# A change to a kernel

A Trainium2 kernel in raw Bass. Each change is traced through the code before it is run; then its result is given, and at the end why.

## The inputs

From the reference program:

~~~python
kernel_name = 'mk_vit_tower_cls_d1_tok_img768_r4_b87bd7'
~~~

The reference program's inputs, by name, type and shape:

~~~text
x: float32 [16, 3, 96, 96]
cls_tok: float32 [1, 1, 192]
L0_tok_W: float32 [3840, 192]
L0_tok_b: float32 [192]
L0_tok_gamma: float32 [192]
L0_tok_beta: float32 [192]
L0_attn_w_qkv: float32 [192, 576]
L0_attn_b_qkv: float32 [576]
L0_attn_w_l: float32 [12, 12]
L0_attn_b_l: float32 [12]
L0_attn_w_w: float32 [12, 12]
L0_attn_b_w: float32 [12]
L0_attn_w_proj: float32 [192, 192]
L0_attn_b_proj: float32 [192]
L0_ffn_router_w: float32 [8, 192]
L0_ffn_w1: float32 [8, 512, 192]
L0_ffn_w2: float32 [8, 192, 512]
~~~

## The kernel

This version passes the check below. Parts that the changes do not touch are left out, as marked.

~~~python
from contextlib import ExitStack
import concourse.bass as bass
from concourse import mybir
F32 = mybir.dt.float32
U32 = mybir.dt.uint32
I32 = mybir.dt.int32
ALU = mybir.AluOpType
ACT = mybir.ActivationFunctionType
AX = mybir.AxisListType
P = 128
IMAGES = 16
SIDE = 96
PATCH = 16
GRID = SIDE // PATCH
TOK = GRID * GRID + 1
T = IMAGES * TOK
TILES = -(-T // P)
TP = TILES * P
TAIL = T - (TILES - 1) * P
C = 192
HC = C // 2
HEADS = 12
DH = C // HEADS
SCALE = DH ** -0.5
EXPERTS = 8
INNER = 512
IC = INNER // P
TOPK = 2
FIXED = EXPERTS
SLOTS = (TOPK * T - EXPERTS) // P + EXPERTS
LOOSE = SLOTS - FIXED
LATE = 3
SENT = SLOTS - LATE
GATHERED = 2
REGION = TILES * P
SPARE = EXPERTS * REGION
NOID = 4 * TILES * P
NOROW = SPARE + 2 * P
FILL = 7
FAR = 1 << 13
WIN = PATCH + 2
KIN = 3 * WIN * WIN
KC = -(-(KIN + 1) // P)
SHIFTS = 5
LEAD = 2
CHUNK_ORDER = tuple(range(KC))
def window_places():
    places = []
    for ch in range(3):
        for y in range(WIN):
            for x in range(WIN):
                hits = [(s, y - dy, x - dx) for s, (dy, dx) in enumerate(OFFSETS)
                        if 0 <= y - dy < PATCH and 0 <= x - dx < PATCH]
                places.append((ch, y, x, hits))
    return sorted(places, key=lambda p: -len(p[3]))
OFFSETS = ((1, 1), (2, 2), (2, 0), (0, 2), (0, 0))
PLACES = window_places()
PLANES = tuple(max(len(p[3]) for p in PLACES[P * k:P * k + P]) for k in range(KC))
CHUNK_W = tuple(n * C + LEAD * P for n in PLANES)
CHUNK_AT = tuple(sum(CHUNK_W[:k]) for k in range(KC + 1))
PAIRS = IMAGES // 2
GM = HEADS * TOK
GQ = HEADS // 3
CHK = 3 * TOK
EPS = 1e-5
STEP = 0.1
QH = 310
CW = C + 1
CR = C + EXPERTS
RING = 4
VWS = 3
PART = 2
EMB_BANKS = (0, 1, 2, 3, 3)
TILE_AFTER = {((P * (i + 1) - 1) // TOK if i < TILES - 1 else IMAGES - 1) // 2: i for i in range(TILES)}
def build(nc, patches, pixels, gamma, base, ident, w_in, mix_l, bias_l, mix_w, bias_w,
          w_out, w_out_t, router, consts, tokens, w1, w2, out):
    with ExitStack() as ctx:
        def sb(name, shape, dt=F32):
            return ctx.enter_context(nc.sbuf_tensor(name, shape, dt))
        def sem(name):
            return ctx.enter_context(nc.semaphore(name))
        ps = ctx.enter_context(nc.psum_tensor("ps", [P, 8, 512], F32))
        early = sb("early", [P, 2 * IMAGES * GM])
        chunk = [early[:, CHUNK_AT[k]:CHUNK_AT[k + 1]] for k in range(KC)]
        ks = early[:, :].rearrange("p (c b n) -> p c b n", c=2, b=IMAGES)
        taken = [0]
        def part(size):
            taken[0] += size
            assert taken[0] <= 2 * IMAGES * GM
            return early[:, taken[0] - size:taken[0]]
        yg = part(TILES * TOPK * C).rearrange("p (i k n) -> p i k n", i=TILES, k=TOPK)
        xg = part(SLOTS * CW).rearrange("p (s n) -> p s n", s=SLOTS)
        xgt = part(3 * 2 * P).rearrange("p (b c t) -> p b c t", b=3, c=2)
        ht = part(2 * INNER).rearrange("p (b i t) -> p b i t", b=2, i=IC)
        place_in = part(LATE * TP).rearrange("p (l t) -> p l t", l=LATE)
        yo = part(4 * C).rearrange("p (b n) -> p b n", b=4)
        xrows = nc.dram_tensor("xrows", (NOROW, CW), F32, kind="Internal").ap()
        vrows = nc.dram_tensor("vrows", (T, C), F32, kind="Internal").ap()
        shares = nc.dram_tensor("shares", (TOPK * TP, 1), F32, kind="Internal").ap()
        yrows = nc.dram_tensor("yrows", (TOPK * TP, C), F32, kind="Internal").ap()
        gam = sb("gam", [P, C])
        bas = sb("bas", [P, TILES, C])
        half = sb("half", [P, 1])
        ve = sb("ve", [P, 3 * TILES])
        mu = sb("mu", [P, TILES, 2])
        re = sb("re", [P, TILES])
        idn = sb("idn", [P, P])
        wqkv = sb("wqkv", [P, 2, 3 * C + EXPERTS])
        wl = sb("wl", [HC, 2, HEADS])
        wm = sb("wm", [CHK, GQ, C])
        bw = sb("bw", [HC, 2])
        wo = sb("wo", [P, 2, CR])
        rw = sb("rw", [HC, 2, EXPERTS])
        con = sb("con", [P, CONSTS[-1]])
        cuts = [con[:, a:z] for a, z in zip((0,) + CONSTS, CONSTS)]
        earlier_token = cuts[0]
        steps = cuts[1].rearrange("p (e i) -> p e i", e=EXPERTS)
        upto_expert = cuts[2].rearrange("p (e f) -> p e f", e=EXPERTS)
        place_no, first_row, region, iot = cuts[3:7]
        ids = cuts[7].rearrange("p (i k o) -> p i k o", i=TILES, o=1)
        zero = sb("zero", [P, FILL, CW])
        xid = sb("xid", [P, TILES, TOPK, CW])
        sid = sb("sid", [P, SLOTS], U32)
        row_token = sb("row_token", [P, LATE])
        row_share = sb("row_share", [P, LATE])
        w1r = sb("w1r", [P, RING, 2, INNER])
        ring2 = sb("ring2", [P, RING * IC * C])
        w2r = ring2[:, :].rearrange("p (b i n) -> p b i n", b=RING, i=IC)
        later = ring2[:, :].rearrange("p (i k t) -> p i k t", i=TILES - LEAD, k=KC)
        ones = sb("ones", [P, P])
        wsum = sb("wsum", [P, KC, C])
        wls = sb("wls", [HC, 2, HEADS])
        h = sb("h", [P, TILES, C])
        xn = sb("xn", [P, TILES, C])
        xnt = sb("xnt", [P, 2, TP])
        vn = sb("vn", [P, TILES, CR])
        numbers = wsum[:, :, :].rearrange("p k n -> p (k n)")[:, 0:TP + GATHERED * P]
        token_no = numbers[:, 0:TP]
        place_nos = numbers[:, TP:].rearrange("p (e n) -> p e n", e=GATHERED)
        taking = sb("taking", [P, TILES, GATHERED, P])
        wot = taking[0:HC, 0:2, :, :]
        v3 = sb("v3", [CHK, IMAGES, C])
        qk = sb("qk", [P, 4, TP])
        ot = sb("ot", [P, 2, TP])
        st = sb("st", [P, TILES, 6])
        mv = sb("mv", [P, TILES, 2])
        rs = sb("rs", [P, TILES])
        r2s = sb("r2s", [P, TILES])
        nb = sb("nb", [P, TILES])
        nm = sb("nm", [P, TILES])
        spread = sb("spread", [P, TILES])
        raw = sb("raw", [P, TILES, EXPERTS])
        xsum = sb("xsum", [HC + 1, 2, IMAGES])
        vb = sb("vb", [HC, 2, IMAGES])
        prob = sb("prob", [P, 2, GM])
        mx = sb("mx", [P, 2, HEADS])
        sm = sb("sm", [P, 2, HEADS])
        pt = sb("pt", [P, 2, GQ, P])
        on = sb("on", [P, C])
# ... lines 160 to 168 left out
        before = sb("before", [P, TILES, EXPERTS])
# ... lines 170 to 195 left out
        ld_bl = sem("ld_bl")
# ... lines 197 to 199 left out
        ones_set = sem("ones_set")
# ... lines 201 to 203 left out
        score_pads_set = sem("score_pads_set")
        mix_pads_set = sem("mix_pads_set")
        wide_pads_set = sem("wide_pads_set")
        w_summed = sem("w_summed")
# ... lines 208 to 221 left out
        qk_ready = sem("qk_ready")
        ks_pair = sem("ks_pair")
# ... lines 224 to 227 left out
        ks_act = sem("ks_act")
# ... lines 229 to 297 left out
        def _(sp):
            for k in CHUNK_ORDER:
                if k == KC // 2:
                    sp.dma_start(gam[:, :], gamma).then_inc(ld_gam, 16)
                    sp.dma_start(rw[:, :, :], router).then_inc(ld_rw, 16)
                sp.dma_start(chunk[k], patches[P * CHUNK_AT[k]:P * CHUNK_AT[k + 1]].rearrange("(p n) -> p n", p=P)).then_inc(ld_c[k], 16)
            def pixels_in(i):
                sp.dma_start(later[:, i - LEAD, :, :].rearrange("p k t -> p (k t)"), pixels[i - LEAD]).then_inc(ld_p[i], 16)
# ... lines 306 to 309 left out
            for lo, hi in ((0, HC), (HC, HC + 1)):
                sp.dma_start(wqkv[lo:hi, :, 0:3 * C], w_in[lo:hi]).then_inc(ld_qkv, 16)
            pixels_in(3)
            sp.dma_start(wl[:, :, :], mix_l).then_inc(ld_mix, 16)
            for lo, hi in ((0, HC), (HC, CHK)):
                sp.dma_start(wm[lo:hi, :, :], mix_w[lo:hi]).then_inc(ld_wm, 16)
            sp.dma_start(bw[:, :], bias_w).then_inc(ld_wm, 16)
            pixels_in(4)
            sp.wait_ge(out_pad_set, 1)
            for lo, hi in ((0, HC), (HC, HC + 1)):
                sp.dma_start(wo[lo:hi, :, 0:C], w_out[lo:hi]).then_inc(ld_rt, 16)
            sp.dma_start(wot, w_out_t).then_inc(ld_rt, 16)
            sp.dma_start(con[:, :], consts).then_inc(ld_rt, 16)
            for i in range(TILES):
# ... lines 324 to 329 left out
                for r in range(3):
                    for lo, hi in ((0, 32), (32, TOK)):
                        sp.dma_start(v3[TOK * r + lo:TOK * r + hi, a:z, :], keys[lo:hi]).then_inc(v_back[i], 16)
                if i == 2:
                    sp.wait_ge(zero_set, 2)
                    sp.dma_start(xrows.rearrange("(p a s) n -> p a (s n)", p=P, s=FILL),
                                 zero[:, :, :].rearrange("p s n -> p (s n)").unsqueeze(1).to_broadcast([P, NOROW // (P * FILL), FILL * CW])).then_inc(cleared, 16)
                if i == 3:
                    sp.dma_start(yrows.rearrange("(s p) n -> p s n", p=P),
                                 zero[:, 0, 0:C].unsqueeze(1).to_broadcast([P, TOPK * TILES, C])).then_inc(cleared, 16)
            sp.wait_ge(tok_done, TILES)
            sp.dma_start(numbers, tokens).then_inc(ld_no, 16)
# ... lines 342 to 354 left out
            def rows_in(t):
                if t < FIXED:
                    sp.dma_start(xg[:, t, :], xrows[REGION * t:REGION * t + P, :]).then_inc(ld_g[t], 16)
                else:
                    row = nc.sync.value_load(rown[0:1, t - FIXED:t - FIXED + 1], min_val=0, max_val=SPARE)
                    sp.dma_start(xg[:, t, :], xrows[bass.ds(row, P), :]).then_inc(ld_g[t], 16)
# ... lines 361 to 384 left out
        def _(pool):
            nc.gpsimd.memset(ones[:, :], 1.0).then_inc(ones_set, 1)
            pool.wait_ge(ones_set, 1)
            nc.gpsimd.memset(wqkv[HC:P, :, :], 0.0).then_inc(in_pad_set, 1)
            pool.wait_ge(in_pad_set, 1)
            nc.gpsimd.memset(zero[:, :, 0:C], 0.0).then_inc(zero_set, 1)
# ... lines 391 to 394 left out
            def root(n, var, to, eps_sem, signal, count):
                nc.gpsimd.tensor_scalar(ve[:, n:n + 1], var, EPS, None, ALU.add).then_inc(eps_sem, 1)
                pool.wait_ge(eps_sem, count)
                nc.gpsimd.tensor_tensor(to, ve[:, n:n + 1], half[:, :], ALU.pow).then_inc(signal, 1)
            def first_norm(i):
                n = SPREADS.index((0, i)) + 1
                pool.wait_ge(spread_ready, n)
                root(n - 1, mu[:, i, 1:2], re[:, i:i + 1], eps_in, rs_ready, n)
            def second_norm(i):
                n = SPREADS.index((1, i)) + 1
                pool.wait_ge(spread_ready, n)
                root(n - 1, mv[:, i, 1:2], rs[:, i:i + 1], eps_in, rs_ready, n)
# ... lines 407 to 412 left out
            def values_here(j):
                pool.wait_ge(v_back[min(i for i in range(TILES) if WHOLE[i + 1] >= 2 * j + 2)], 96)
                if j >= VWS:
                    pool.wait_ge(pv_done, j - VWS + 1)
            def values_mixed(j, a):
                for q in range(0, GQ, PART):
                    nc.gpsimd.tensor_tensor(
                        vw[0:CHK, j % VWS, a, q:q + PART, :], v3[:, 2 * j + a, :].unsqueeze(1).to_broadcast([CHK, PART, C]),
                        wm[:, q:q + PART, :], ALU.mult).then_inc(vw_set, 1)
            def root2(i):
                pool.wait_ge(spread2_ready, i + 1)
                root(2 * TILES + i, mv[:, i, 1:2], r2s[:, i:i + 1], eps2_in, rs2_ready, i + 1)
            def scatter(i, choices=range(TOPK)):
                n = P if i < TILES - 1 else TAIL
                pool.wait_ge(idx_ready, i + 1)
                for k in choices:
                    pool.wait_ge(row_made if k else x2_ready, i + 1)
                    nc.gpsimd.indirect_dma_start(
                        out=xrows, out_offset=bass.IndirectOffsetOnAxis(ap=sidx[0:n, k, i:i + 1], axis=0),
                        in_=xid[0:n, i, k, :], in_offset=None, bounds_check=SPARE - 1, oob_is_err=False).then_inc(scattered, 16)
# ... lines 433 to 447 left out
            def share_out(i):
                pool.wait_ge(oh_set, i + 1)
                nc.gpsimd.tensor_tensor(om[:, i, :], oh[:, 0, i, :], oh[:, 1, i, :], ALU.add).then_inc(m_ready, 1)
                pool.wait_ge(m_ready, i + 1)
                nc.gpsimd.tensor_tensor(before[:, i + 1, :], before[:, i, :] if i else region, om[:, i, :], ALU.add).then_inc(before_set, 1)
            second_norm(TILES - 1)
            pool.wait_ge(ld_rt, 64)
# ... lines 455 to 484 left out
            def slot_ids(t):
                pool.wait_ge(ld_g[t], 16)
                nc.gpsimd.tensor_copy(sid[:, t:t + 1], xg[:, t, C:CW]).then_inc(sid_ready, 1)
            def row_shares(t):
                pool.wait_ge(sid_ready, t + 1)
                pool.wait_ge(wk_out, 16)
                pool.wait_ge(share_set, 1)
                nc.gpsimd.indirect_dma_start(
                    out=row_share[:, t - SENT:t - SENT + 1], out_offset=None, in_=shares,
                    in_offset=bass.IndirectOffsetOnAxis(ap=sid[:, t:t + 1], axis=0),
                    bounds_check=TOPK * TP - 1, oob_is_err=False).then_inc(share_in[t - SENT], 16)
            slot_ids(0)
            slot_ids(1)
            for t in range(SENT):
                slot_ids(t + 2)
                pool.wait_ge(sid_ready, t + 1)
                pool.wait_ge(y_ready, t + 1)
                nc.gpsimd.indirect_dma_start(
                    out=yrows, out_offset=bass.IndirectOffsetOnAxis(ap=sid[:, t:t + 1], axis=0),
                    in_=yo[:, t % 4, :], in_offset=None, bounds_check=TOPK * TP - 1, oob_is_err=False).then_inc(y_out[t % 4], 16)
                if t >= SENT - 2:
                    row_shares(t + 2)
            slot_ids(SLOTS - 1)
            row_shares(SLOTS - 1)
            for b in range(4):
                pool.wait_ge(y_out[b], 16 * len(range(b, SENT, 4)))
        @block.scalar
        def _(act):
            nc.scalar.preload_act_table_set("natural_log_exp_and_others")
            act.wait_ge(ones_set, 1)
            def clear(to, signal):
                one = ones[HC:P, 0:1]
                for d in range(len(to.shape) - 2):
                    one = one.unsqueeze(1)
                nc.scalar.activation(to, one.to_broadcast(list(to.shape)), ACT.Copy, scale=0.0).then_inc(signal, 1)
            clear(wo[HC:P, :, :], out_pad_set)
            clear(qk[HC:P, 0:2, :], score_pads_set)
            act.wait_ge(score_pads_set, 1)
            nc.scalar.activation(qk[HC:HC + 1, 0, :], ones[HC:HC + 1, 0:1].to_broadcast([1, TP]), ACT.Copy).then_inc(score_pads_set, 1)
            clear(early[HC:P, CHUNK_AT[-1]:], score_pads_set)
            clear(pt[HC:P, :, :, :], mix_pads_set)
            for b in range(VWS):
                clear(vw[HC:P, b, :, :, :], mix_pads_set)
            act.wait_ge(tok_done, LEAD)
            act.wait_ge(w_summed, KC)
            nc.scalar.dma_start(ks[HC:HC + 1, 0, :, :].rearrange("p b n -> p (b n)"), bias_l).then_inc(ld_bl, 16)
            for b in range(RING - 1):
                clear(w1r[HC:P, b, :, :], wide_pads_set)
            def normal_t(i):
                act.wait_ge(xnt_ps, i + 1)
                nc.scalar.activation(xnt[0:HC, :, P * i:P * i + P], ps[0:HC, 5, 0:2 * P].rearrange("p (c t) -> p c t", c=2),
                                     ACT.Copy).then_inc(xnt_ready, 1)
            def values_out(i):
                act.wait_ge(vn_ps, i + 1)
                nc.scalar.activation(vn[:, i, :], ps[:, 7, 0:CR], ACT.Copy).then_inc(vn_ready, 1)
            def queries_keys_out(i):
                act.wait_ge(qk_ps, i + 1)
                nc.scalar.activation(qk[0:HC, :, P * i:P * i + P], ps[0:HC, 6, :].rearrange("p (n t) -> p n t", n=4),
                                     ACT.Copy).then_inc(qk_ready, 1)
            def scale_keys(c, g, a, z):
                nc.scalar.activation(
                    ks[0:HC, c, a:z, g * TOK:(g + 1) * TOK], qk[0:HC, 2 + c, a * TOK:z * TOK].rearrange("p (b m) -> p b m", m=TOK),
                    ACT.Copy, scale=wls[:, c, g:g + 1]).then_inc(ks_act, 1)
            def normal(i):
                act.wait_ge(spread2_ready, i + 1)
                nc.scalar.activation(nm[:, i:i + 1], mv[:, i, 0:1], ACT.Copy, scale=-1.0).then_inc(nm_ready, 1)
                act.wait_ge(rs2_ready, i + 1)
                act.wait_ge(nm_ready, i + 1)
                nc.scalar.activation(nb[:, i:i + 1], nm[:, i:i + 1], ACT.Copy, scale=r2s[:, i:i + 1]).then_inc(nb_ready, 1)
                act.wait_ge(nb_ready, i + 1)
                nc.scalar.activation(xid[:, i, 0, 0:C], h[:, i, :], ACT.Identity, bias=nb[:, i:i + 1], scale=r2s[:, i:i + 1]).then_inc(x2_ready, 1)
                nc.scalar.activation(xid[:, i, 1, 0:C], h[:, i, :], ACT.Identity, bias=nb[:, i:i + 1], scale=r2s[:, i:i + 1]).then_inc(row_made, 1)
            def expo(j):
                act.wait_ge(sub_done, j + 1)
                nc.scalar.activation(prob[:, j % 2, :], prob[:, j % 2, :], ACT.Exp).then_inc(exp_done, 1)
            def natural(j):
                act.wait_ge(pv_done, j + 1)
                if j >= 1:
                    act.wait_ge(ot_ps, j)
                nc.scalar.activation(on[:, :], ps[:, 2, 0:C], ACT.Copy).then_inc(oh_ready, 1)
            def turned(j):
                act.wait_ge(pt_ps, j + 1)
                if j >= 2:
                    act.wait_ge(pv_done, j - 1)
                nc.scalar.activation(pt[0:CHK, j % 2, :, :], ps[0:CHK, 4 + j % 2, :].rearrange("p (c n) -> p c n", c=GQ),
                                     ACT.Copy).then_inc(pt_done, 1)
            def scale_some(lo, hi, c, a, z):
                for g in range(lo, hi):
                    scale_keys(c, g, a, z)
            normal_t(0)
# ... lines 575 to 577 left out
            queries_keys_out(1)
            act.wait_ge(wl_scaled, 1)
            act.wait_ge(qk_ready, 2)
            scale_some(0, 6, 1, *PAIR_2)
            values_out(1)
# ... lines 583 to 587 left out
            queries_keys_out(2)
            act.wait_ge(qk_ready, 3)
            scale_some(0, 4, 0, *GROUP_B)
            values_out(2)
# ... lines 592 to 596 left out
            for j in range(1, PAIRS):
# ... lines 598 to 600 left out
                if j == 3:
                    act.wait_ge(qk_ready, TILES)
                    scale_some(0, 8, 1, *GROUP_C)
                if j == 4:
# ... lines 605 to 625 left out
            normal(4)
            act.wait_ge(lg_ready, 1)
            nc.scalar.activation(pr[:, :, :], lg[:, :, :], ACT.Exp).then_inc(ex_ready, 1)
            act.wait_ge(gather_ps, 1)
            nc.scalar.activation(xgt[0:HC, 0:GATHERED, 1, :], ps[0:HC, 1, 0:GATHERED * P].rearrange("p (s t) -> p s t", s=GATHERED),
                                 ACT.Copy).then_inc(taken_ready, 1)
            act.wait_ge(half_set, 1)
            nc.scalar.activation(warm[:, :], half[:, :], ACT.Silu)
            for s in range(SLOTS + 1):
                if s == GATHERED + 1:
                    act.wait_ge(wk_ready, 1)
                    nc.scalar.dma_start(shares.rearrange("(k p i) o -> p k (i o)", k=TOPK, p=P), wk[:, :, :]).then_inc(wk_out, 16)
                if s < SLOTS:
                    act.wait_ge(hid_ps, s + 1)
                    nc.scalar.activation(ht[:, s % 2, :, :], ps[:, s % 2, :].rearrange("p (i t) -> p i t", i=IC), ACT.Silu).then_inc(hid_ready, 1)
                if s >= 1:
                    act.wait_ge(y_ps, s)
                    if s >= 5:
                        act.wait_ge(y_out[(s - 1) % 4], 16 * ((s - 1) // 4))
                    if s - 1 < SENT:
                        nc.scalar.activation(yo[:, (s - 1) % 4, :], ps[:, 4 + (s - 1) % 2, 0:C], ACT.Copy).then_inc(y_ready, 1)
                    else:
                        l = s - 1 - SENT
                        act.wait_ge(share_in[l], 16)
                        nc.scalar.activation(yo[:, (s - 1) % 4, :], ps[:, 4 + (s - 1) % 2, 0:C], ACT.Copy,
                                             scale=row_share[:, l:l + 1]).then_inc(y_ready, 1)
            for i in range(1, TILES, 2):
                act.wait_ge(late_done, i + 1)
                nc.scalar.dma_start(out[P * i:P * i + P, :], h[:, i, :]).then_inc(stored, 16)
        @block.vector
        def _(dve):
            count = [0]
            def link(ins):
                count[0] += 1
                ins.then_inc(dchain, 1)
                dve.wait_ge(dchain, count[0])
            nc.vector.memset(xnt[HC:P, :, :], 1.0).then_inc(pads_set, 1)
            nc.vector.memset(ot[HC:P, :, :], 1.0).then_inc(pads_set, 1)
            nc.vector.memset(ot[0:HC, :, T:TP], 0.0).then_inc(pads_set, 1)
            for k in CHUNK_ORDER:
                dve.wait_ge(ld_c[k], 16)
# ... lines 667 to 670 left out
                    n -= m
                nc.vector.tensor_tensor(wsum[:, k, :], chunk[k][:, 0:C], chunk[k][:, C:2 * C], ALU.add).then_inc(w_summed, 1)
            def first(i):
                dve.wait_ge(tok_done, i + 1)
                link(nc.vector.bn_stats(st[:, i, :], ps[:, EMB_BANKS[i], 0:C]))
                nc.vector.bn_aggr(mu[:, i, :], st[:, i, :]).then_inc(spread_ready, 1)
                dve.wait_ge(spread_ready, SPREADS.index((0, i)) + 1)
                nc.vector.scalar_tensor_tensor(out=h[:, i, :], in0=ps[:, EMB_BANKS[i], 0:C], scalar=mu[:, i, 0:1], in1=gam[:, :],
                                               op0=ALU.subtract, op1=ALU.mult).then_inc(emb_read, 1)
            def second(i):
                dve.wait_ge(emb_read, i + 1)
                dve.wait_ge(rs_ready, SPREADS.index((0, i)) + 1)
                link(nc.vector.scalar_tensor_tensor(out=h[:, i, :], in0=h[:, i, :], scalar=re[:, i:i + 1], in1=bas[:, i, :],
                                                    op0=ALU.mult, op1=ALU.add))
                link(nc.vector.bn_stats(st[:, i, :], h[:, i, :]))
                nc.vector.bn_aggr(mv[:, i, :], st[:, i, :]).then_inc(spread_ready, 1)
            def third(i):
                dve.wait_ge(rs_ready, SPREADS.index((1, i)) + 1)
                nc.vector.tensor_scalar(xn[:, i, :], h[:, i, :], mv[:, i, 0:1], rs[:, i:i + 1],
                                        ALU.subtract, ALU.mult).then_inc(xn_ready, 1)
            def keys(j, c):
                dve.wait_ge(qk_ready, (74 * j + 73) // P + 1)
                nc.vector.tensor_tensor(
                    ks[0:HC, c, 2 * j:2 * j + 2, :].rearrange("p a (g m) -> p a g m", g=HEADS),
                    qk[0:HC, 2 + c, 2 * j * TOK:2 * (j + 1) * TOK].rearrange("p (a m) -> p a m", a=2).unsqueeze(2).to_broadcast([HC, 2, HEADS, TOK]),
                    wls[:, c, :].unsqueeze(1).unsqueeze(3).to_broadcast([HC, 2, HEADS, TOK]), ALU.mult).then_inc(ks_pair, 1)
            def value_sums(n):
                a, z = VSUM[n]
                dve.wait_ge(xnt_ready, (z * TOK - 1) // P + 1)
                for c in range(2):
                    rows = HC + 1 - c
                    nc.vector.reduce_sum(xsum[0:rows, c, a:z], xnt[0:rows, c, a * TOK:z * TOK].rearrange("p (b m) -> p b m", m=TOK), AX.X).then_inc(xs_ready, 1)
            def value_bias(n):
                a, z = VSUM[n]
                dve.wait_ge(vs_ps, n + 1)
                for c in range(2):
                    nc.vector.tensor_scalar(vb[:, c, a:z], ps[0:HC, 3, VS_AT + c * IMAGES + a:VS_AT + c * IMAGES + z], bw[:, c:c + 1], None, ALU.mult).then_inc(vb_ready, 1)
            dve.wait_ge(w_summed, KC)
            dve.wait_ge(ld_gam, 16)
            first(0)
            first(1)
            dve.wait_ge(ld_bas, 16)
            second(0)
            second(1)
            third(0)
            first(2)
            third(1)
            dve.wait_ge(ld_mix, 16)
            nc.vector.tensor_scalar(wls[:, :, :], wl[:, :, :], SCALE, None, ALU.mult).then_inc(wl_scaled, 1)
            dve.wait_ge(rw_ps, 1)
            nc.vector.scalar_tensor_tensor(out=wqkv[0:HC, :, 3 * C:], in0=ps[0:HC, 7, 0:EXPERTS].unsqueeze(1).to_broadcast([HC, 2, EXPERTS]),
                                           scalar=-1.0 / C, in1=rw[:, :, :], op0=ALU.mult, op1=ALU.add).then_inc(rw_ready, 1)
            second(2)
            third(2)
# ... lines 725 to 728 left out
            def soft_a(j):
                b = j % 2
                dve.wait_ge(s_done, j + 1)
                sc = ps[:, b, 0:GM].rearrange("p (g m) -> p g m", g=HEADS)
                link(nc.vector.reduce_max(mx[:, b, :], sc, AX.X))
                if j >= 2:
                    dve.wait_ge(pt_ps, j - 1)
                nc.vector.tensor_tensor(prob[:, b, :].rearrange("p (g m) -> p g m", g=HEADS), sc,
                                        mx[:, b, :].unsqueeze(2).to_broadcast([P, HEADS, TOK]), ALU.subtract).then_inc(sub_done, 1)
            def soft_b(j):
                b = j % 2
                dve.wait_ge(exp_done, j + 1)
                pb = prob[:, b, :].rearrange("p (g m) -> p g m", g=HEADS)
                link(nc.vector.reduce_sum(sm[:, b, :], pb, AX.X))
                shares = ps[:, b, GM:GM + HEADS]
                link(nc.vector.reciprocal(shares, sm[:, b, :]))
                nc.vector.tensor_tensor(pb, pb, shares.unsqueeze(2).to_broadcast([P, HEADS, TOK]), ALU.mult).then_inc(p_done, 1)
            def router_seen():
                dve.wait_ge(vs_ps, 1)
                dve.wait_ge(out_pad_set, 1)
                nc.vector.tensor_copy(wo[:, :, C:], ps[:, 3, WO_AT:WO_AT + 2 * EXPERTS].rearrange("p (c e) -> p c e", c=2)).then_inc(wo_ready, 1)
            def heads_out(j):
                dve.wait_ge(ot_ps, j + 1)
                dve.wait_ge(vb_ready, 2 if 2 * j + 2 <= VSUM[0][1] else 4)
                nc.vector.tensor_tensor(
                    ot[0:HC, :, 2 * j * TOK:2 * (j + 1) * TOK].rearrange("p c (a t) -> p c a t", a=2),
                    ps[0:HC, 6, 0:2 * P].rearrange("p (c a t) -> p c a t", c=2, a=2)[:, :, :, 0:TOK],
                    vb[:, :, 2 * j:2 * j + 2].unsqueeze(3).to_broadcast([HC, 2, 2, TOK]), ALU.add).then_inc(ot_done, 1)
            def norm2a(i):
                dve.wait_ge(pj_done, i + 1)
                nc.vector.tensor_tensor(h[:, i, :], h[:, i, :], ps[:, OUT_BANKS[i], 0:C], ALU.add).then_inc(h1_ready, 1)
                dve.wait_ge(h1_ready, i + 1)
                link(nc.vector.bn_stats(st[:, i, :], h[:, i, :]))
                nc.vector.bn_aggr(mv[:, i, :], st[:, i, :]).then_inc(spread2_ready, 1)
            def score(i):
                dve.wait_ge(pj_done, i + 1)
                dve.wait_ge(vn_ready, i + 1)
                nc.vector.scalar_tensor_tensor(out=raw[:, i, :], in0=ps[:, OUT_BANKS[i], C:CR], scalar=rs[:, i:i + 1], in1=vn[:, i, C:CR],
                                               op0=ALU.mult, op1=ALU.add).then_inc(raw_read, 1)
            def choose(i):
                dve.wait_ge(raw_read, i + 1)
                link(nc.vector.max(top[:, i, :], raw[:, i, :]))
                nc.vector.max_index(tid[:, i, :], top[:, i, :], raw[:, i, :]).then_inc(tid_ready, 1)
                dve.wait_ge(tid_ready, i + 1)
                nc.vector.tensor_tensor(oh[:, :, i, :], iot.unsqueeze(1).to_broadcast([P, TOPK, EXPERTS]),
                                        tid[:, i, 0:TOPK].unsqueeze(2).to_broadcast([P, TOPK, EXPERTS]), ALU.is_equal).then_inc(oh_set, 1)
            def counted(i):
                dve.wait_ge(oh_set, i + 1)
                dve.wait_ge(m_ready, i)
                nc.vector.tensor_tensor(om[:, i, :], oh[:, 0, i, :], oh[:, 1, i, :], ALU.add).then_inc(m_ready, 1)
                if i < TILES - 1:
                    dve.wait_ge(m_ready, i + 1)
                    dve.wait_ge(before_set, i)
                    nc.vector.tensor_tensor(before[:, i + 1, :], before[:, i, :], om[:, i, :], ALU.add).then_inc(before_set, 1)
            def place(i):
                dve.wait_ge(rank_ps, i + 1)
                nc.vector.tensor_tensor(
                    s4[:, :, i, :], oh[:, :, i, :],
                    ps[:, RANK_BANKS[i], RANK_AT[i]:RANK_AT[i] + EXPERTS].unsqueeze(1).to_broadcast([P, TOPK, EXPERTS]), ALU.mult).then_inc(rank_read, 1)
            def take(i):
                if i == 0:
                    dve.wait_ge(ld_no, 16)
                    dve.wait_ge(wo_ready, 1)
                dve.wait_ge(rank_ps, i + 1)
                nc.vector.tensor_tensor(
                    taking[:, i, :, :], place_nos,
                    ps[:, RANK_BANKS[i], RANK_AT[i]:RANK_AT[i] + GATHERED].unsqueeze(2).to_broadcast([P, GATHERED, P]),
                    ALU.is_equal).then_inc(taking_set, 1)
            def row_numbers(i):
                dve.wait_ge(rank_read, i + 1)
                link(nc.vector.reduce_sum(sl[:, :, i], s4[:, :, i, :], AX.X))
                nc.vector.tensor_copy(sidx[:, :, i], sl[:, :, i]).then_inc(idx_ready, 1)
# ... lines 801 to 881 left out
            nc.vector.tensor_tensor(lg[:, :, :], lg[:, :, :], spread[:, :].unsqueeze(2).to_broadcast([P, TILES, EXPERTS]),
                                    ALU.mult).then_inc(lg_ready, 1)
            dve.wait_ge(gather_ps, 1)
            nc.vector.tensor_copy(xgt[0:HC, 0:GATHERED, 0, :], ps[0:HC, 0, 0:GATHERED * P].rearrange("p (s t) -> p s t", s=GATHERED)).then_inc(taken_ready, 1)
# ... lines 886 to 888 left out
            nc.vector.tensor_tensor(pr[:, :, :], pr[:, :, :], r2[:, :].unsqueeze(2).to_broadcast([P, TILES, EXPERTS]),
                                    ALU.mult).then_inc(pr_ready, 1)
            dve.wait_ge(counts_ps, 1)
            link(nc.vector.tensor_tensor(over[:, :, :], ps[:, 6, 0:EXPERTS].unsqueeze(2).to_broadcast([P, EXPERTS, TILES - 1]),
# ... lines 893 to 920 left out
            def late_places(s):
                l = s - SENT
                dve.wait_ge(ld_g[s], 16)
                link(nc.vector.tensor_scalar(row_token[:, l:l + 1], xg[:, s, C:CW], float(TP), -float(TP), ALU.is_ge, ALU.mult))
                link(nc.vector.tensor_tensor(row_token[:, l:l + 1], row_token[:, l:l + 1], xg[:, s, C:CW], ALU.add))
                nc.vector.tensor_scalar(place_in[:, l, :], token_no, row_token[:, l:l + 1], None, ALU.is_equal).then_inc(place_set, 1)
            def late_share(i):
                rows = P if i < TILES - 1 else TAIL
                dve.wait_ge(late_ps, i + 1)
                dve.wait_ge(routed, ROUTED.index((i, 1)) + 1)
                nc.vector.tensor_tensor(h[0:rows, i, :], h[0:rows, i, :], ps[0:rows, LATE_BANKS[i], 0:C], ALU.add).then_inc(late_done, 1)
            def routed_share(i, k):
                n = ROUTED.index((i, k))
                if k == 0:
                    dve.wait_ge(back[i], 16)
                    dve.wait_ge(wk_ready, 1)
                    dve.wait_ge(row_made, i + 1)
                else:
                    dve.wait_ge(routed, ROUTED.index((i, 0)) + 1)
                rows = P if i < TILES - 1 else TAIL
                nc.vector.scalar_tensor_tensor(out=h[0:rows, i, :], in0=yg[0:rows, i, k, :], scalar=wk[0:rows, k, i:i + 1],
                                               in1=h[0:rows, i, :], op0=ALU.mult, op1=ALU.add).then_inc(routed, 1)
            weights()
            for s in range(GATHERED, SLOTS):
# ... lines 945 to 953 left out
        def _(pe):
# ... lines 955 to 962 left out
            def embed(i, some=CHUNK_ORDER):
                pe.wait_ge(ld_p[i], 16)
                if i == 4:
                    pe.wait_ge(emb_read, 4)
                for k in some:
                    m = nc.tensor.matmul(ps[:, EMB_BANKS[i], 0:C], later[:, i - LEAD, k, :], wsum[:, k, :],
                                         start=(k == CHUNK_ORDER[0]), stop=(k == CHUNK_ORDER[-1]))
                if some[-1] == CHUNK_ORDER[-1]:
                    m.then_inc(tok_done, 1)
            def turn_normal(i):
                pe.wait_ge(xn_ready, i + 1)
                if i >= 1:
                    pe.wait_ge(xnt_ready, i)
                if i == 4:
                    pe.wait_ge(pt_done, 2)
                for c in range(2):
                    m = nc.tensor.transpose(ps[0:HC, 5, P * c:P * c + P], xn[:, i, HC * c:HC * c + HC], idn[:, :])
                m.then_inc(xnt_ps, 1)
            def values(i):
                pe.wait_ge(xnt_ready, i + 1)
                if i >= 1:
                    pe.wait_ge(vn_ready, i)
                else:
                    pe.wait_ge(rw_ready, 1)
                for c in range(2):
                    m = nc.tensor.matmul(ps[:, 7, 0:CR], xnt[:, c, P * i:P * i + P], wqkv[:, c, 2 * C:],
                                         start=(c == 0), stop=(c == 1))
                m.then_inc(vn_ps, 1)
            def queries_keys(i):
                pe.wait_ge(xnt_ready, i + 1)
                if i >= 1:
                    pe.wait_ge(qk_ready, i)
                if i >= 3:
                    pe.wait_ge(ot_done, i - 2)
                for n in range(4):
                    for c in range(2):
                        m = nc.tensor.matmul(ps[:, 6, P * n:P * n + P], wqkv[:, c, HC * n:HC * n + P],
                                             xnt[:, c, P * i:P * i + P], start=(c == 0), stop=(c == 1))
                m.then_inc(qk_ps, 1)
            def scores(j):
                if j >= 2:
                    pe.wait_ge(p_done, j - 1)
                for c in range(2):
                    if (j, c) in KEYS_ACT:
                        pe.wait_ge(ks_act, KEYS_ACT[j, c])
                    else:
                        pe.wait_ge(ks_pair, KEYS_DVE.index((j, c)) + 1)
                    for a in range(2):
                        img = 2 * j + a
                        m = nc.tensor.matmul(ps[64 * a:64 * a + 64, j % 2, 0:GM], qk[:, c, img * TOK:img * TOK + 64],
                                             ks[:, c, img, :], start=(c == 0), stop=(c == 1))
                m.then_inc(s_done, 1)
            def turn(j):
                pe.wait_ge(p_done, j + 1)
                if j >= 2:
                    pe.wait_ge(pt_done, j - 1)
                if j in (1, 3):
                    pe.wait_ge(xnt_ready, TILES - 1 if j == 1 else TILES)
                for c in range(GQ):
                    m = nc.tensor.transpose(ps[0:CHK, 4 + j % 2, P * c:P * c + P], prob[:, j % 2, CHK * c:CHK * c + CHK], idn[:, :])
                m.then_inc(pt_ps, 1)
            def weigh(j):
                b = j % 2
                pe.wait_ge(pt_done, j + 1)
                pe.wait_ge(vw_set, 2 * (GQ // PART) * (j + 1))
                if j >= 1:
                    pe.wait_ge(oh_ready, j)
                for q in range(GQ):
                    for a in range(2):
                        m = nc.tensor.matmul(ps[64 * a:64 * a + 64, 2, 0:C], pt[:, b, q, 64 * a:64 * a + 64],
                                             vw[:, j % VWS, a, q, :], start=(q == 0), stop=(q == GQ - 1))
                m.then_inc(pv_done, 1)
            def turn_out(j):
                pe.wait_ge(oh_ready, j + 1)
                if j >= 1:
                    pe.wait_ge(ot_done, j)
                if j <= 2:
                    pe.wait_ge(qk_ready, j + 3)
                for c in range(2):
                    m = nc.tensor.transpose(ps[0:HC, 6, P * c:P * c + P], on[:, HC * c:HC * c + HC], idn[:, :])
                m.then_inc(ot_ps, 1)
            def value_totals(n):
# ... lines 1045 to 1062 left out
            def project(i):
                pe.wait_ge(ot_done, {v: k for k, v in TILE_AFTER.items()}[i] + 1)
                pe.wait_ge(vb_ready, 2 if i <= 1 else 4)
                if i == 0:
                    pe.wait_ge(wo_ready, 1)
                elif i < TILES - 1:
                    pe.wait_ge(h1_ready, i)
                    pe.wait_ge(raw_read, i)
                for c in range(2):
                    m = nc.tensor.matmul(ps[:, OUT_BANKS[i], 0:CR], ot[:, c, P * i:P * i + P], wo[:, c, :], start=(c == 0), stop=(c == 1))
                m.then_inc(pj_done, 1)
# ... lines 1074 to 1088 left out
            def counts():
                pe.wait_ge(m_ready, TILES)
                nc.tensor.matmul(ps[:, 6, 0:EXPERTS], ones[:, :], before[:, 4, :], start=True, stop=False)
                nc.tensor.matmul(ps[:, 6, 0:EXPERTS], ones[0:TAIL, :], om[0:TAIL, 4, :], start=False, stop=True).then_inc(counts_ps, 1)
            def gather(i):
                n = P if i < TILES - 1 else TAIL
                if i == 0:
                    pe.wait_ge(p_done, PAIRS)
                pe.wait_ge(x2_ready, i + 1)
                pe.wait_ge(taking_set, i + 1)
                for c in range(2):
                    m = nc.tensor.matmul(ps[0:HC, c, 0:GATHERED * P], xid[0:n, i, 0, HC * c:HC * c + HC],
                                         taking[0:n, i, :, :].rearrange("p s t -> p (s t)"), start=(i == 0), stop=(i == TILES - 1))
                if i == TILES - 1:
                    m.then_inc(gather_ps, 1)
# ... lines 1104 to 1117 left out
            queries_keys(1)
            pe.wait_ge(ld_bl, 16)
            pe.wait_ge(score_pads_set, 3)
            scores(0)
            values(1)
# ... lines 1123 to 1175 left out
            def importance():
                pe.wait_ge(pr_ready, 1)
                for i in range(TILES):
                    n = P if i < TILES - 1 else TAIL
                    m = nc.tensor.matmul(ps[:, 7, 0:EXPERTS], ones[0:n, :], pr[0:n, i, :], start=(i == 0), stop=(i == TILES - 1))
                m.then_inc(imp_ps, 1)
# ... lines 1182 to 1191 left out
            def turn_in(s):
                pe.wait_ge(ld_g[s], 16)
                if s > GATHERED + 1:
                    pe.wait_ge(xgt_ready, s - GATHERED - 1)
                else:
                    pe.wait_ge(rows_ready, 1)
                for c in range(2):
                    m = nc.tensor.transpose(ps[0:HC, TURN_BANKS[s % 2], P * c:P * c + P], xg[:, s, HC * c:HC * c + HC], idn[:, :])
                m.then_inc(xg_ps, 1)
# ... lines 1201 to 1213 left out
            def narrow(s):
                pe.wait_ge(hid_ready, s + 1)
                pe.wait_ge(ld_w2[s % RING], 16 * (s // RING + 1))
                if s >= 2:
                    pe.wait_ge(y_ready, s - 1)
                else:
                    pe.wait_ge(pt_done, PAIRS)
                for q in range(IC):
                    m = nc.tensor.matmul(ps[:, 4 + s % 2, 0:C], ht[:, s % 2, q, :], w2r[:, s % RING, q, :],
                                         start=(q == 0), stop=(q == IC - 1))
                m.then_inc(y_ps, 1)
# ... lines 1225 to 1257 left out
CONSTS = [P, EXPERTS * (TILES - 1), EXPERTS * EXPERTS, LOOSE, LOOSE, EXPERTS, EXPERTS, TILES * TOPK]
CONSTS = tuple(sum(CONSTS[:i + 1]) for i in range(len(CONSTS)))
ROUTED = ((0, 0), (1, 0), (0, 1), (1, 1), (2, 0), (3, 0), (2, 1), (3, 1), (4, 0), (4, 1))
LATE_BANKS = (2, 3, 6, 7, 1)
OUT_BANKS = (3, 3, 3, 3, 2)
TURN_BANKS = (6, 3)
RANK_BANKS = (7, 7, 7, 3, 7)
VSUM = ((0, 10), (10, IMAGES))
VS_AT = 2 * C
WO_AT = VS_AT + 2 * IMAGES
RANK_AT = (CR,) * TILES
SPREADS = [(0, 0), (0, 1), (1, 0), (1, 1), (0, 2), (1, 2), (0, 3), (1, 3), (0, 4), (1, 4)]
WHOLE = [0] + [P * (i + 1) // TOK for i in range(TILES - 1)] + [IMAGES]
PAIR_2, GROUP_B, GROUP_C, PAIR_7 = (4, 6), (6, 10), (12, IMAGES), (14, IMAGES)
KEYS_DVE = ((0, 0), (0, 1), (1, 0), (1, 1), (2, 0), (3, 1), (4, 1), (5, 0), (5, 1), (6, 0))
KEYS_ACT = {(2, 1): HEADS, (3, 0): 2 * HEADS, (4, 0): 2 * HEADS, (6, 1): 3 * HEADS, (7, 1): 3 * HEADS, (7, 0): 4 * HEADS}
def kernel(x, cls_tok, L0_tok_W, L0_tok_b, L0_tok_gamma, L0_tok_beta, L0_attn_w_qkv, L0_attn_b_qkv, L0_attn_w_l, L0_attn_b_l,
# ... lines 1275 to 1287 left out
    for r, (ch, y, x0, hits) in enumerate(PLACES):
        body[r, :, 1:] = win[:, ch, :, :, y, x0].reshape(IMAGES, TOK - 1)
        for n, (s, dy, dx) in enumerate(hits):
            planes[n, r] = Ws[s, ch, dy, dx]
    body[KIN, :, 1:] = 1.0
    planes[0, KIN] = f(L0_tok_b)
    cols = cols.reshape(KC, P, TP)
    planes = planes.reshape(SHIFTS, KC, P, C)
    patches = np.concatenate([np.concatenate([planes[n, k] for n in range(PLANES[k])] + [cols[k, :, :LEAD * P]], axis=1).ravel()
                              for k in range(KC)])
    pixels = cols[:, :, LEAD * P:].reshape(KC, P, TILES - LEAD, P).transpose(2, 1, 0, 3).reshape(TILES - LEAD, P, KC * P)
    base = np.zeros((TP, C), np.float32)
    base[:T] = f(L0_tok_beta)
    base[0:T:TOK] = f(cls_tok).reshape(C)
    base = base.reshape(TILES, P, C).transpose(1, 0, 2)
    def halves(w, bias=None):
        w = w.reshape(2, HC, -1).transpose(1, 0, 2)
        if bias is None:
            return w
        row = np.zeros((1, 2, w.shape[2]), np.float32)
        row[0, 0] = bias
        return np.concatenate([w, row])
    start = REGION * np.arange(EXPERTS)
    steps = FAR + start[:, None] + P * np.arange(1, TILES)
    region = np.zeros((P, EXPERTS), np.float32)
    region[0] = FAR + start
    rows = lambda *r: np.broadcast_to(np.concatenate([np.asarray(a, np.float32).ravel() for a in r]), (P, sum(np.size(a) for a in r)))
    consts = np.concatenate([
        np.triu(np.ones((P, P), np.float32), 1) - FAR * np.eye(P, dtype=np.float32),
        rows(steps, np.tril(np.ones((EXPERTS, EXPERTS))), np.arange(LOOSE), P * np.arange(1, LOOSE + 1)),
        region, rows(np.arange(EXPERTS)),
        np.arange(TOPK * TP, dtype=np.float32).reshape(TOPK, P, TILES).transpose(1, 2, 0).reshape(P, -1)], axis=1)
    w_w = f(L0_attn_w_w)
    arrays = {
        "patches": patches, "pixels": pixels,
        "gamma": np.broadcast_to(f(L0_tok_gamma), (P, C)), "base": base, "ident": np.eye(P, dtype=np.float32),
        "w_in": halves(f(L0_attn_w_qkv), f(L0_attn_b_qkv)),
        "mix_l": halves(np.repeat(f(L0_attn_w_l), DH, axis=0)),
        "bias_l": np.tile(np.repeat(f(L0_attn_b_l), TOK), IMAGES)[None],
        "mix_w": np.repeat(np.repeat(w_w.reshape(GQ, 3, HEADS).transpose(1, 0, 2), TOK, axis=0), DH, axis=2),
        "bias_w": np.repeat(f(L0_attn_b_w), DH).reshape(2, HC).T,
        "w_out": halves(f(L0_attn_w_proj), f(L0_attn_b_proj)),
        "w_out_t": np.pad(halves(f(L0_attn_w_proj), f(L0_attn_b_proj)), ((0, P - HC - 1), (0, 0), (0, 0))).reshape(P, 2, 2, HC).transpose(3, 2, 1, 0),
        "router": halves(f(L0_ffn_router_w).T),
        "consts": consts,
        "tokens": np.broadcast_to(np.concatenate([np.arange(TP).reshape(P, TILES).T.ravel()] + [REGION * e + np.arange(P) for e in range(GATHERED)]).astype(np.float32), (P, TP + GATHERED * P)),
        "w1": f(L0_ffn_w1).transpose(2, 0, 1).reshape(2, HC, EXPERTS, INNER).transpose(1, 2, 0, 3),
        "w2": f(L0_ffn_w2).transpose(2, 0, 1).reshape(IC, P, EXPERTS, C).transpose(1, 2, 0, 3),
    }
    nc = bacc.Bacc("TRN2", target_bir_lowering=False, num_devices=1)
    sent, args = {}, []
    for name, a in arrays.items():
        sent[f"in_{name}"] = np.ascontiguousarray(a)
        args.append(nc.dram_tensor(f"in_{name}", a.shape, F32, kind="ExternalInput").ap())
    args.append(nc.dram_tensor("out", (T, C), F32, kind="ExternalOutput").ap())
    build(nc, *args)
    r = run(nc, [sent], core_ids=[0])
    return r.results[0]["out"].reshape(IMAGES, TOK, C)
~~~

## The check

Each version is built for the chip and then run in the instruction-level simulator with its race detector on. The run must end, and the outputs must be finite and agree with the reference within bounds. A version can fail by a data race, a semaphore race, a deadlock, NaN or inf, wrong values, a read of memory that it has not written, or a refusal by the build. The simulator fills memory that was never written with NaN and refuses most reads of bytes that still belong to an earlier tile. The race detector takes semaphore waits and drains, with what follows from them, as order. Queue order serves between TensorE's matmuls and transposes, except in the row-tile case below; on another engine it does not order a compute instruction's write after an earlier compute instruction's read, whatever the distance. It also counts as data races, when nothing orders them, two engines on one PSUM bank and 32-partition quadrant, reads included; two matmuls from different row tiles of one tiling mode into one bank and quadrant; and two Pool instructions in which different Q7 cores both read or both write the same 16 partitions, the cores being counted from each operand's start partition. A wait on an engine's compute instruction covers its earlier compute instructions. Most reads of SBUF or PSUM bytes last written under another tensor's name are refused, padding included.

## Change 1, to the kernel above

~~~diff
--- before.py
+++ after.py
@@ -19,6 +19,7 @@
 TAIL = T - (TILES - 1) * P
 C = 192
 HC = C // 2
+REST = C - P
 HEADS = 12
 DH = C // HEADS
 SCALE = DH ** -0.5
@@ -106,7 +107,7 @@
         re = sb("re", [P, TILES])
         idn = sb("idn", [P, P])
         wqkv = sb("wqkv", [P, 2, 3 * C + EXPERTS])
-        wl = sb("wl", [HC, 2, HEADS])
+        wl = sb("wl", [P, 2, HEADS])
         wm = sb("wm", [CHK, GQ, C])
         bw = sb("bw", [HC, 2])
         wo = sb("wo", [P, 2, CR])
@@ -129,7 +130,7 @@
         later = ring2[:, :].rearrange("p (i k t) -> p i k t", i=TILES - LEAD, k=KC)
         ones = sb("ones", [P, P])
         wsum = sb("wsum", [P, KC, C])
-        wls = sb("wls", [HC, 2, HEADS])
+        wls = sb("wls", [P, 2, HEADS])
         h = sb("h", [P, TILES, C])
         xn = sb("xn", [P, TILES, C])
         xnt = sb("xnt", [P, 2, TP])
@@ -518,16 +519,18 @@
                     one = one.unsqueeze(1)
                 nc.scalar.activation(to, one.to_broadcast(list(to.shape)), ACT.Copy, scale=0.0).then_inc(signal, 1)
             clear(wo[HC:P, :, :], out_pad_set)
-            clear(qk[HC:P, 0:2, :], score_pads_set)
+            nc.scalar.activation(qk[REST:P, 3, :], ones[REST:P, 0:1].to_broadcast([P - REST, TP]), ACT.Copy, scale=0.0).then_inc(score_pads_set, 1)
             act.wait_ge(score_pads_set, 1)
-            nc.scalar.activation(qk[HC:HC + 1, 0, :], ones[HC:HC + 1, 0:1].to_broadcast([1, TP]), ACT.Copy).then_inc(score_pads_set, 1)
-            clear(early[HC:P, CHUNK_AT[-1]:], score_pads_set)
+            nc.scalar.activation(qk[REST:REST + 1, 3, :], ones[REST:REST + 1, 0:1].to_broadcast([1, TP]), ACT.Copy).then_inc(score_pads_set, 1)
+            rest_of = 2 * IMAGES * GM - CHUNK_AT[-1]
+            nc.scalar.activation(early[REST:P, CHUNK_AT[-1]:], ones[REST:P, 0:1].to_broadcast([P - REST, rest_of]), ACT.Copy, scale=0.0).then_inc(score_pads_set, 1)
             clear(pt[HC:P, :, :, :], mix_pads_set)
             for b in range(VWS):
                 clear(vw[HC:P, b, :, :, :], mix_pads_set)
             act.wait_ge(tok_done, LEAD)
             act.wait_ge(w_summed, KC)
-            nc.scalar.dma_start(ks[HC:HC + 1, 0, :, :].rearrange("p b n -> p (b n)"), bias_l).then_inc(ld_bl, 16)
+            act.wait_ge(score_pads_set, 3)
+            nc.scalar.dma_start(ks[REST:REST + 1, 1, :, :].rearrange("p b n -> p (b n)"), bias_l).then_inc(ld_bl, 16)
             for b in range(RING - 1):
                 clear(w1r[HC:P, b, :, :], wide_pads_set)
             def normal_t(i):
@@ -539,12 +542,13 @@
                 nc.scalar.activation(vn[:, i, :], ps[:, 7, 0:CR], ACT.Copy).then_inc(vn_ready, 1)
             def queries_keys_out(i):
                 act.wait_ge(qk_ps, i + 1)
-                nc.scalar.activation(qk[0:HC, :, P * i:P * i + P], ps[0:HC, 6, :].rearrange("p (n t) -> p n t", n=4),
-                                     ACT.Copy).then_inc(qk_ready, 1)
+                nc.scalar.activation(qk[:, 0:3, P * i:P * i + P], ps[:, 6, 0:3 * P].rearrange("p (n t) -> p n t", n=3), ACT.Copy)
+                nc.scalar.activation(qk[0:REST, 3, P * i:P * i + P], ps[0:REST, 6, 2 * P:3 * P], ACT.Copy).then_inc(qk_ready, 1)
             def scale_keys(c, g, a, z):
                 nc.scalar.activation(
-                    ks[0:HC, c, a:z, g * TOK:(g + 1) * TOK], qk[0:HC, 2 + c, a * TOK:z * TOK].rearrange("p (b m) -> p b m", m=TOK),
-                    ACT.Copy, scale=wls[:, c, g:g + 1]).then_inc(ks_act, 1)
+                    ks[0:P if c == 0 else REST, c, a:z, g * TOK:(g + 1) * TOK],
+                    qk[0 if c == 0 else REST:P, 1 + c, a * TOK:z * TOK].rearrange("p (b m) -> p b m", m=TOK),
+                    ACT.Copy, scale=wls[0 if c == 0 else REST:P, c, g:g + 1]).then_inc(ks_act, 1)
             def normal(i):
                 act.wait_ge(spread2_ready, i + 1)
                 nc.scalar.activation(nm[:, i:i + 1], mv[:, i, 0:1], ACT.Copy, scale=-1.0).then_inc(nm_ready, 1)
@@ -689,11 +693,12 @@
                 nc.vector.tensor_scalar(xn[:, i, :], h[:, i, :], mv[:, i, 0:1], rs[:, i:i + 1],
                                         ALU.subtract, ALU.mult).then_inc(xn_ready, 1)
             def keys(j, c):
+                lo = 0 if c == 0 else REST
                 dve.wait_ge(qk_ready, (74 * j + 73) // P + 1)
                 nc.vector.tensor_tensor(
-                    ks[0:HC, c, 2 * j:2 * j + 2, :].rearrange("p a (g m) -> p a g m", g=HEADS),
-                    qk[0:HC, 2 + c, 2 * j * TOK:2 * (j + 1) * TOK].rearrange("p (a m) -> p a m", a=2).unsqueeze(2).to_broadcast([HC, 2, HEADS, TOK]),
-                    wls[:, c, :].unsqueeze(1).unsqueeze(3).to_broadcast([HC, 2, HEADS, TOK]), ALU.mult).then_inc(ks_pair, 1)
+                    ks[0:P - lo, c, 2 * j:2 * j + 2, :].rearrange("p a (g m) -> p a g m", g=HEADS),
+                    qk[lo:P, 1 + c, 2 * j * TOK:2 * (j + 1) * TOK].rearrange("p (a m) -> p a m", a=2).unsqueeze(2).to_broadcast([P - lo, 2, HEADS, TOK]),
+                    wls[lo:P, c, :].unsqueeze(1).unsqueeze(3).to_broadcast([P - lo, 2, HEADS, TOK]), ALU.mult).then_inc(ks_pair, 1)
             def value_sums(n):
                 a, z = VSUM[n]
                 dve.wait_ge(xnt_ready, (z * TOK - 1) // P + 1)
@@ -994,9 +999,9 @@
                     pe.wait_ge(qk_ready, i)
                 if i >= 3:
                     pe.wait_ge(ot_done, i - 2)
-                for n in range(4):
+                for n in range(3):
                     for c in range(2):
-                        m = nc.tensor.matmul(ps[:, 6, P * n:P * n + P], wqkv[:, c, HC * n:HC * n + P],
+                        m = nc.tensor.matmul(ps[:, 6, P * n:P * n + P], wqkv[:, c, P * n:P * n + P],
                                              xnt[:, c, P * i:P * i + P], start=(c == 0), stop=(c == 1))
                 m.then_inc(qk_ps, 1)
             def scores(j):
@@ -1009,7 +1014,7 @@
                         pe.wait_ge(ks_pair, KEYS_DVE.index((j, c)) + 1)
                     for a in range(2):
                         img = 2 * j + a
-                        m = nc.tensor.matmul(ps[64 * a:64 * a + 64, j % 2, 0:GM], qk[:, c, img * TOK:img * TOK + 64],
+                        m = nc.tensor.matmul(ps[64 * a:64 * a + 64, j % 2, 0:GM], qk[:, 3 * c, img * TOK:img * TOK + 64],
                                              ks[:, c, img, :], start=(c == 0), stop=(c == 1))
                 m.then_inc(s_done, 1)
             def turn(j):
@@ -1318,11 +1323,13 @@
         region, rows(np.arange(EXPERTS)),
         np.arange(TOPK * TP, dtype=np.float32).reshape(TOPK, P, TILES).transpose(1, 2, 0).reshape(P, -1)], axis=1)
     w_w = f(L0_attn_w_w)
+    packed = np.concatenate([np.arange(P), C + np.arange(P), np.arange(P, C), C + np.arange(P, C), np.arange(2 * C, 3 * C)])
+    mix_l = np.repeat(f(L0_attn_w_l), DH, axis=0)
     arrays = {
         "patches": patches, "pixels": pixels,
         "gamma": np.broadcast_to(f(L0_tok_gamma), (P, C)), "base": base, "ident": np.eye(P, dtype=np.float32),
-        "w_in": halves(f(L0_attn_w_qkv), f(L0_attn_b_qkv)),
-        "mix_l": halves(np.repeat(f(L0_attn_w_l), DH, axis=0)),
+        "w_in": halves(f(L0_attn_w_qkv)[:, packed], f(L0_attn_b_qkv)[packed]),
+        "mix_l": np.stack([mix_l[:P], np.concatenate([np.zeros((REST, HEADS), np.float32), mix_l[P:]])], axis=1),
         "bias_l": np.tile(np.repeat(f(L0_attn_b_l), TOK), IMAGES)[None],
         "mix_w": np.repeat(np.repeat(w_w.reshape(GQ, 3, HEADS).transpose(1, 0, 2), TOK, axis=0), DH, axis=2),
         "bias_w": np.repeat(f(L0_attn_b_w), DH).reshape(2, HC).T,
~~~

### Trace

1. The diff, in order:
   - `REST = C - P` = 64 is new.
   - `wl` and `wls` grow from 96 to 128 partitions.
   - The pads of `qk` move from planes 0:2, rows 96:128, to plane 3, rows 64:128. The row of ones moves to row 64 of plane 3, and the clear of the tail of `early` starts at row 64.
   - `bias_l` goes to `ks[64:65, 1]`, after a new wait on `score_pads_set` 3.
   - `queries_keys_out` becomes two activations from PSUM bank 6.
   - `scale_keys` and `keys` take 128 rows for c=0 and 64 rows, from partition 64 to partition 0, for c=1.
   - `queries_keys` makes three products of 128 columns.
   - `scores` uses plane `3 * c`.
   - On the host, the `w_in` columns are permuted and `mix_l` is stacked anew.

2. Host layout. `packed` has 128+128+64+64+192 = 576 indices: q 0..127, k 0..127, q 128..191, k 128..191, then v. v still starts at 2C = 384, so `values`, which reads `wqkv[:, c, 2 * C:]`, is unaffected. Weight and bias get the same permutation. `mix_l` stacks (128,12) with 64 zero rows plus rows 128..191, giving (128,2,12), which is the shape of `wl`. All of `wl` is loaded and all of `wls` is written, so no row is left unwritten.

3. Products. For n=0 the weight columns are 0:128 (q low), for n=1 128:256 (k low), for n=2 256:384. The last puts q high on partitions 0..63 and k high on 64..127. Output columns are 0:384 of bank 6, and each group opens with `start` and closes before the next. The contraction still covers 128 rows with the bias row at 96 and zeros beyond it. These values are right.

4. Evacuation. The first activation writes `qk[:, 0:3, ...]` from 3×128 columns. The second writes `qk[0:64, 3, ...]` from `ps[0:64, 6, 256:384]`, which is q high. Does the first one, which lost its increment, leave readers uncovered? `qk_ready` is raised by the second on the same engine, and a wait on that covers earlier compute instructions of the engine. The counts remain one per tile. PE's `pe.wait_ge(qk_ready, i)` therefore protects both reads of bank 6.

5. Bank 6, quadrant 3, is now read by ScalarE as well. PE already wrote 128 output rows there. `queries_keys(1)` waits for `qk_ready` 1, and `queries_keys(3)` waits for `qk_ready` 3 and `ot_done` 1. `turn_out(0)` waits for `qk_ready` 3, `turn_out(2)` for 5. The VectorE reader in `heads_out` uses rows 0:96, which were in conflict range before too, under unchanged waits. The widened read meets no new partner.

6. Pads of `qk`. Plane 3, rows 64:128, is zeroed over all 640 columns. After `act.wait_ge(score_pads_set, 1)` row 64 becomes one. The tile copies write rows 0:64 of that plane, disjoint from this. Planes 0 to 2 are written whole and need no pad. `ones` is 128 rows, awaited by `ones_set`. Both broadcast shapes fit: [64, 640] and [64, 6016].

7. Tail of `early`. With 5,5,5,5,5,3,2,2 planes, `CHUNK_AT[-1]` = 32·192 + 8·256 = 8192. `early` has 2·16·444 = 14208 columns, so `rest_of` is 6016. Plane c=1 of `ks` spans 7104..14208. Are rows 65..127 at columns 7104..8191 ever written? They hold chunks 6 and 7, loaded over all 128 partitions under the name `early` and finite. They meet zeros in `qk` plane 3, so the contribution is 0. Columns from 8192 on are cleared. No NaN arises.

8. The bias DMA writes partition 64, columns 7104..14207, which overlaps the ScalarE clear. `act.wait_ge(score_pads_set, 3)` stands in front of it, and exactly three increments have been issued by then: clear, ones row, tail clear. Against chunk readers, `tok_done` 2 and `w_summed` 8 stand as before. PE waits for `ld_bl` 16 and `score_pads_set` 3 before `scores(0)`. This overlap is ordered, and no other instruction shares those semaphore values.

9. Keys. c=0: `ks[0:128, 0]` = `qk[0:128, 1]` times `wls[0:128, 0]`. c=1: `ks[0:64, 1]` = `qk[64:128, 2]` times `wls[64:128, 1]`, the stacked high mix rows. On VectorE both SBUF inputs start at partition 64, the same quadrant, so the warning in the Trainium skill on VectorE about inputs of different start quadrants does not apply. The output at partition 0 is allowed to differ. Shapes are [64,2,12,37] throughout. ScalarE input and scale both start at 64. First trip j=0: columns 0..73, `qk_ready` 1. Middle j=3, c=1: 222..295, `qk_ready` 3. Last DVE j=6: 444..517, `qk_ready` 5. GROUP_C, 444..591, awaits 5.

10. Rows 96..127 of `ks` plane 0 used to keep chunk data. Does a new write there overtake an embed read? The write waits for `qk_ready`, with the same protection the rows below 96 rely on. All chunk rows were read together, so those rows are no worse placed.

11. Scores. c=0 sums 128 dims. c=1 sums 64 dims plus 1·bias plus zeros. That is 192 dims and one bias, as before. Image 9 reads q columns 333..396, reaching into tile 3, while `keys(4, 1)` waits only for `qk_ready` 3. Is tile 3 ordered? The PE sequence there is left out. The columns and the signal point (end of the tile's evacuation) are the same, so the change adds no exposure. `KEYS_ACT` counts stay one increment per head.

12. Later overlays. `xgt` sits at columns 5201..5968 of `early`. Rows 96..127 there now hold scaled keys rather than chunk data: finite, last written under `early`, and met by zeroed `w1r[HC:P]` as far as printed (`widen` is left out). The key writes precede `scores`, through `ks_pair` and `ks_act`, hence any later PE read. `xg`, `yg`, `place_in` and `yo` rewrite all the rows that are later read from them after the attention reads, which already spanned 128 partitions.

13. Space and legality. `wl` and `wls` reserve the same bytes on every partition, so nothing grows. Starts 0 and 64 with 64 or 128 partitions are ordinary. Rounding order in the scores shifts slightly in fp32, a small risk for routing ties only.

14. Forecast: no fault was found. The riskiest new access is the bias DMA into partition 64 of `ks` plane 1 over a region ScalarE has just cleared; `act.wait_ge(score_pads_set, 3)` closes it. What uncertainty remains lies in unprinted lines that might touch `qk` planes or padding.

Verdict before the run: it passes the check (chance of passing: 88 in 100).

### Result

The version passed the check. It also gave the right result on a Trainium2 chip.

## Why change 1 passed

A near version failed with a data race:

~~~text
RaceCondition: Single-core race (core 0)
WRITE(early) without proper synchronization with prior op WRITE(early) which is Activation instruction #4, but this WRITE is only synchronized with Activation instructions through #2. The current op is SDMA packets on HWDGE queue of Activation (qActDynamicHW) engines 0 (#0 on engine 0).
Prior Instruction I-805 : ACT Activation out=[dt.float32@early_set+917504:[[14208, 64], [1, 6016]]] in=[dt.float32@ones_set+8192:[[128, 64], [0, 6016]], 0, 0, 0] func=ActivationFunctionType.Copy  update:S[score_pads_set]++1
[cut]
~~~

From that version to this one:

~~~diff
--- before.py
+++ after.py
@@ -530,4 +530,5 @@
             act.wait_ge(tok_done, LEAD)
             act.wait_ge(w_summed, KC)
+            act.wait_ge(score_pads_set, 3)
             nc.scalar.dma_start(ks[REST:REST + 1, 1, :, :].rearrange("p b n -> p (b n)"), bias_l).then_inc(ld_bl, 16)
             for b in range(RING - 1):
~~~

The easiest place to break is the bias load. In the old layout `bias_l` went to row 96 of `ks` plane 0, columns 0..7103 of `early`. The tail clear starts at column 8192, so the two never met. Now the DMA writes `ks[REST:REST + 1, 1]`, row 64, columns 7104..14207, and the clear covers rows 64..127, columns 8192..14207. They share row 64 over 6016 columns.

Issue order on the ScalarE queue does not make the activation complete before the DMA writes. `act.wait_ge(score_pads_set, 3)` does: the three increments come from the plane 3 clear, the row of ones and the tail clear.

The near version lacks only that line. Its message names Activation instruction #4, output `[[14208, 64], [1, 6016]]`, the tail clear, against a DMA write on `qActDynamicHW`. Order reached only #2, which fits `act.wait_ge(score_pads_set, 1)`: #1 clears `wo`, #2 clears plane 3, #3 writes the ones. PE's own wait for 3 before `scores(0)` orders the matmuls, not the DMA against the clear.

The deciding rule, that a wait and not queue position orders these writes, comes from the check and the message. On a chip without the wait, a late clear could zero part of the bias row (not run).

The trace in hindsight. The forecast was right. Step 8 decided it, and step 14 named the same access and line. Two small slips. Step 10 says "Rows 96..127 of `ks` plane 0 used to keep chunk data"; row 96 held `bias_l`, and only 97..127 kept chunk data. Step 12 repeats this with "rather than chunk data" for the `xgt` columns 5201..5968. Neither alters a conclusion. The plane counts, 8192, 6016 and the tile waits recount correctly.

Steps 10 and 11 close partly by comparison with the old code. Step 11 leans on PE lines left out, and step 12 on `widen`, left out as well. The pass settles the doubts about those lines for the simulator, and the right result on the chip supports the values there.

To carry over. When a change moves a DMA's destination onto bytes that an activation on the issuing queue has just cleared, recompute both column and partition ranges, and look for a wait that covers that clear, or an explicit drain, before the DMA.
